# A change to a kernel

A Trainium2 kernel in raw Bass. Each change is traced through the code before it is run; then its result is given, and at the end why.

## The inputs

From the reference program:

~~~python
kernel_name = 'mk_sandwich_d1_jaxref_r8_67650f'
_drawn_inputs = setup_inputs
def setup_inputs(seed: int=0):
    np.random.seed(seed)
    _w = jnp.asarray
    def _L0_attn_setup():
        import jax, jax.numpy as jnp
        import numpy as np
        B, T, C = (4, 512, 256)
        key = jax.random.key(seed)
        k0, k1, k2, k3 = jax.random.split(key, 4)
        s = 0.02
        x = jax.random.normal(k0, (B, T, C), jnp.float32)
        W_act = jax.random.normal(k1, (C, 2 * C), jnp.float32) * s
        W_val = jax.random.normal(k2, (C, C), jnp.float32) * s
        W_rec = jax.random.normal(k3, (C, 2 * C), jnp.float32) * s
        return {'x': x, 'W_act': W_act, 'W_val': W_val, 'W_rec': W_rec}
    _L0_attn_in = _L0_attn_setup()
    def _L0_ffn_setup():
        import jax, jax.numpy as jnp
        import numpy as np
        B, S, H = (2, 64, 256)
        E, I, K = (64, 176, 6)
        NS = 2
        SH_I = I * NS
        key = jax.random.key(seed)
        ks = jax.random.split(key, 6)
        s = 0.02
        return {'hidden_states': jax.random.normal(ks[0], (B, S, H), jnp.float32), 'gate_w': jax.random.normal(ks[1], (E, H), jnp.float32) * s, 'experts_w1': jax.random.normal(ks[2], (E, I, H), jnp.float32) * s, 'experts_w2': jax.random.normal(ks[3], (E, H, I), jnp.float32) * s, 'shared_gate_up': jax.random.normal(ks[4], (2 * SH_I, H), jnp.float32) * s, 'shared_down': jax.random.normal(ks[5], (H, SH_I), jnp.float32) * s}
    _L0_ffn_in = _L0_ffn_setup()
    _d = {'L0_attn_x': _L0_attn_in['x'], 'L0_attn_W_act': _L0_attn_in['W_act'], 'L0_attn_W_val': _L0_attn_in['W_val'], 'L0_attn_W_rec': _L0_attn_in['W_rec'], 'L0_ffn_gate_w': _L0_ffn_in['gate_w'], 'L0_ffn_experts_w1': _L0_ffn_in['experts_w1'], 'L0_ffn_experts_w2': _L0_ffn_in['experts_w2'], 'L0_ffn_shared_gate_up': _L0_ffn_in['shared_gate_up'], 'L0_ffn_shared_down': _L0_ffn_in['shared_down']}
    _x0 = _d['L0_attn_x']
    _d['L0_attn_x'] = jax.random.normal(jax.random.fold_in(jax.random.key(seed), 1), (2, 512, 256), dtype=_x0.dtype)
    del _x0
    return _d
def setup_inputs(seed=0):
    import zlib
    import numpy as np
    out = dict(_drawn_inputs(seed))
    spreads = {}
    factors = {}
    for name, (base, spread) in spreads.items():
        noise = np.random.default_rng([zlib.crc32(name.encode()), seed]).standard_normal(out[name].shape)
        drawn = base * np.exp(spread * noise) if base else spread * noise
        out[name] = jnp.asarray(drawn.astype(out[name].dtype))
    for name, factor in factors.items():
        out[name] = (out[name] * factor).astype(out[name].dtype)
    return out
~~~

## The kernel

This version passes the check below. Parts that the changes do not touch are left out, as marked.

~~~python
from contextlib import ExitStack
import concourse.bass as bass
from concourse import mybir
F32 = mybir.dt.float32
BF16 = mybir.dt.bfloat16
I32 = mybir.dt.int32
U32 = mybir.dt.uint32
ALU = mybir.AluOpType
ACT = mybir.ActivationFunctionType
AX = mybir.AxisListType
P = 128
EPS = 1e-5
TOPK = 6
SLOTS = P
RSQRT_MAGIC = float(0x5F3759DF)
def moe_block(nc, x, w_act, w_rec, w_val, gate, w12, w2b, sgu, sd_a, sd_b, out):
    NTOK, C = x.shape
    NT = NTOK // P
    B = 2
    T = NTOK // B
    TB = T // P
    KC = C // P
    E = gate.shape[2]
    I = (w12.shape[2] - C) // KC
    IR = I - P
    IS = sgu.shape[2] // 2
    SC = [(0, P), (P, P), (2 * P, IS - 2 * P)]
    EPAD = E + 4
    RC = 6
    TRASH = P
    AHEAD = 8
    assert NT == 8 and KC == 2 and B == 2 and E % 8 == 0 and 0 < IR <= 64 and len(SC) == 3
    x_rows = nc.dram_tensor("x_rows", [NTOK + TRASH, C], F32).ap()
    acc_rows = [nc.dram_tensor(f"acc_rows{j}", [NTOK + TRASH, C], F32).ap() for j in range(2)]
    with ExitStack() as ctx:
        def sb(name, shape, dt=F32):
            return ctx.enter_context(nc.sbuf_tensor(name, shape, dt))
        def sem(name):
            return ctx.enter_context(nc.semaphore(name))
        bank = [ctx.enter_context(nc.psum_tensor(f"bank{i}", [P, 512], F32)) for i in range(8)]
        ident = sb("ident", [P, P])
        tri = sb("tri", [P, P], BF16)
        ones = sb("ones", [P, P], BF16)
        slot_no = sb("slot_no", [P, SLOTS, NT], BF16)
        trash_no = sb("trash_no", [P, 1])
        zeros = sb("zeros", [P, C])
# ... lines 47 to 55 left out
        work = sb("work", [P, NT, C])
# ... lines 57 to 59 left out
        Z = zbuf[:, 0:2, :].rearrange("p m (b t) -> p m b t", b=B)
# ... lines 61 to 66 left out
        x2nT = sb("x2nT", [P, KC, NTOK])
# ... lines 68 to 71 left out
        nt0 = sb("nt0", [P, NT])
# ... lines 73 to 76 left out
        left = sb("left", [P, NT, E + 2])
        top8 = sb("top8", [P, NT, 8])
        wsum = sb("wsum", [P, NT])
        wnorm = sb("wnorm", [P, NT])
        cw = sb("cw", [P, NT, E])
        mask = sb("mask", [P, NT, E], BF16)
        rank1 = sb("rank1", [P, EPAD, NT], BF16)
        table = sb("table", [P, EPAD, NT, RC], BF16)
        rmax = sb("rmax", [P, 1])
        over_f = sb("over_f", [1, 1])
        over = sb("over", [1, 1], I32)
        over_cw = left[:, :, 0:E]
        hit = sb("hit", [P, 2, SLOTS, NT], BF16)
        tslice = sb("tslice", [P, 2, NT, RC], BF16)
# ... lines 91 to 94 left out
        w12_sb = sb("w12_sb", [P, 8, w12.shape[2]])
        w2b_sb = sb("w2b_sb", [IR, 8, C])
        xg = sb("xg", [P, 8, C])
        xT = sb("xT", [P, 2, KC, P])
        hS = sb("hS", [P, 2, I])
        hT = sb("hT", [P, 2, 2, P])
        yS = sb("yS", [P, 4, C])
        gsil = work2[:, 0:4, :].rearrange("p (a c) d -> p a (c d)", a=2)
        shared = work2[:, :, :]
        y_sh = sb("y_sh", [P, NT, C])
        ow12 = work[:, 0:3, :].rearrange("p a d -> p (a d)")[:, 0:w12.shape[2]]
        ow2b = work[0:IR, 3, :]
        tab_b, x_b, h_b, hT_b, y_b = bank[5], bank[4], (bank[1], bank[6]), (bank[0], bank[7]), bank[2:4]
        x_in = [sem(f"x_in{b}") for b in range(B)]
        w_in = {n: sem(f"in_{n}") for n in ("wact", "wrec", "wval", "gate", "sgu", "sda", "sdb")}
        consts = sem("consts")
# ... lines 111 to 135 left out
        mask_done = sem("mask_done")
        rank_ps = sem("rank_ps")
        w_hi = sem("w_hi")
        rmax_done = sem("rmax_done")
        rmax_ps = sem("rmax_ps")
        over_done = sem("over_done")
        gu_ps = sem("gu_ps")
        gu_sil = sem("gu_sil")
        gu_mul = sem("gu_mul")
        dn_ps = sem("dn_ps")
        dn_cp = sem("dn_cp")
# ... lines 147 to 153 left out
        paced = sem("paced")
        gath = [sem(f"gath{j}") for j in range(8)]
        wld = [sem(f"wld{j}") for j in range(4)]
        tx_ps = sem("tx_ps")
        xT_done = sem("xT_done")
        h_ps = sem("h_ps")
        h_done = sem("h_done")
        hT_ps = sem("hT_ps")
        hT_done = sem("hT_done")
        y_ps = sem("y_ps")
        y_done = sem("y_done")
        scat = [sem("scat0"), sem("scat1")]
        fin_in = [sem(f"fin_in{j}") for j in range(2)]
        fin_done = sem("fin_done")
        out_done = sem("out_done")
        o_ld = sem("o_ld")
        o_cw = sem("o_cw")
        o_x = sem("o_x")
        o_h_ps = sem("o_h_ps")
        o_h = sem("o_h")
        o_t_ps = sem("o_t_ps")
        o_t = sem("o_t")
        o_y_ps = sem("o_y_ps")
        o_y = sem("o_y")
        HEAD = 10
        LOOPS = (E - 16) // 8
        TAIL = HEAD + 8 * LOOPS
        LAST = E + 1
        def pipeline(engine, step):
            for s in range(-1, HEAD):
                step(0, s)
            with engine.Fori(0, LOOPS) as i:
                for u in range(8):
                    step(i, HEAD + u)
            for s in range(TAIL, LAST + 1):
                step(LOOPS, s - 8 * LOOPS)
        def exists(i, c):
            return not isinstance(i, int) or 0 <= 8 * i + c < E
        def later(i, c, n):
            return not isinstance(i, int) or 8 * i + c >= n
        block = ctx.enter_context(nc.Block())
        @block.sync
        def _(sp):
            xt = x.rearrange("(c p) d -> p c d", p=P)
            for b in range(B):
                sp.dma_start(x_sb[:, TB * b:TB * b + TB, :], xt[:, TB * b:TB * b + TB, :]).then_inc(x_in[b], 16)
            sp.dma_start(wact_sb[:], w_act).then_inc(w_in["wact"], 16)
            sp.dma_start(wrec_sb[:], w_rec).then_inc(w_in["wrec"], 16)
            sp.dma_start(wval_sb[:], w_val).then_inc(w_in["wval"], 16)
            sp.dma_start(gate_sb[:], gate).then_inc(w_in["gate"], 16)
            sp.dma_start(sgu_sb[:], sgu).then_inc(w_in["sgu"], 16)
            sp.dma_start(sda_sb[:], sd_a).then_inc(w_in["sda"], 16)
            sp.dma_start(sdb_sb[:], sd_b).then_inc(w_in["sdb"], 16)
            def load_pair(e, j):
                sp.dma_start(w12_sb[:, 2 * j:2 * j + 2, :],
                             w12[bass.ds(e, 2)].rearrange("e p n -> p e n")).then_inc(wld[j], 16)
                sp.dma_start(w2b_sb[:, 2 * j:2 * j + 2, :],
                             w2b[bass.ds(e, 2)].rearrange("e p n -> p e n")).then_inc(wld[j], 16)
            for j in range(4):
                load_pair(2 * j, j)
            sp.wait_ge(consts, 8)
            sp.dma_start(x_rows[NTOK:NTOK + TRASH, :], zeros[:]).then_inc(xrow_out, 16)
            for j in range(2):
                sp.dma_start(acc_rows[j][NTOK:NTOK + TRASH, :], zeros[:]).then_inc(acc_init[j], 16)
            for c in range(NT):
                sp.dma_start(acc_rows[1][P * c:P * c + P, :], zeros[:]).then_inc(acc_init[1], 16)
            xr = x_rows[0:NTOK, :].rearrange("(c p) d -> p c d", p=P)
            for b in range(B):
                sp.wait_ge(xn_done, NT + TB * (b + 1))
                sp.dma_start(xr[:, TB * b:TB * b + TB, :], x2n[:, TB * b:TB * b + TB, :]).then_inc(xrow_out, 16)
            sp.wait_ge(over_done, 1)
            with sp.If(sp.value_load(over[0:1, 0:1], min_val=0, max_val=1)):
                with sp.Fori(0, E) as e:
                    sp.wait_ge(o_y, e * NT + 1)
                    sp.dma_start(ow12, w12[bass.ds(e, 1)].rearrange("e p n -> p (e n)")).then_inc(o_ld, 16)
                    sp.dma_start(ow2b, w2b[bass.ds(e, 1)].rearrange("e p n -> p (e n)")).then_inc(o_ld, 16)
                sp.wait_ge(o_y, E * NT + 1)
            sp.wait_ge(dn_cp, 4)
            sp.dma_start(acc_rows[0][0:NTOK, :].rearrange("(c p) d -> p c d", p=P), y_sh[:]).then_inc(acc_init[0], 16)
            with sp.Fori(0, E // 8 - 1) as i:
                for j in range(4):
                    sp.wait_ge(y_ps, 8 * i + 2 * j + 2)
                    load_pair(8 * i + 8 + 2 * j, j)
            for j in range(2):
                sp.wait_ge(scat[j], 16 * (E // 2))
            for h in range(2):
                for j, dst in enumerate((work, work2)):
                    sp.dma_start(dst[:, TB * h:TB * h + TB, :],
                                 acc_rows[j][0:NTOK, :].rearrange("(c p) d -> p c d", p=P)[:, TB * h:TB * h + TB, :]
                                 ).then_inc(fin_in[h], 16)
            outv = out.rearrange("(c p) d -> p c d", p=P)
            for h in range(2):
                sp.wait_ge(fin_done, h + 1)
                sp.dma_start(outv[:, TB * h:TB * h + TB, :], work[:, TB * h:TB * h + TB, :]).then_inc(out_done, 16)
            sp.wait_ge(out_done, 32)
        @block.gpsimd
        def _(pool):
            pool.memset(ident[:], 0.0).then_inc(consts, 1)
            pool.wait_ge(consts, 1)
            pool.affine_select(out=ident[:], in_=ident[:], compare_op=ALU.not_equal, fill=1.0, base=0,
                               pattern=[[-1, P]], channel_multiplier=1).then_inc(consts, 1)
            pool.memset(zeros[:], 0.0).then_inc(consts, 1)
            pool.memset(ones[:], 1.0).then_inc(consts, 1)
            pool.wait_ge(consts, 4)
            pool.affine_select(out=tri[:], in_=ones[:], compare_op=ALU.is_gt, fill=0.0, base=0,
                               pattern=[[1, P]], channel_multiplier=-1).then_inc(consts, 1)
            pool.memset(xnT[:, :, :, 0:1], 0.0).then_inc(consts, 1)
            pool.iota(slot_no[:], [[1, SLOTS], [0, NT]], base=1, channel_multiplier=0,
                      allow_small_or_imprecise_dtypes=True).then_inc(consts, 1)
            pool.iota(trash_no[:], [[0, 1]], base=NTOK, channel_multiplier=1,
                      allow_small_or_imprecise_dtypes=True).then_inc(consts, 1)
            pool.memset(table[:, E:EPAD, :, :], 0.0).then_inc(consts, 1)
            pool.memset(rank1[:, E:EPAD, :], 0.0).then_inc(consts, 1)
            pool.iota(table[:, 0:E, :, 0], [[0, E], [P, NT]], base=-NTOK, channel_multiplier=0,
                      allow_small_or_imprecise_dtypes=True).then_inc(consts, 1)
            pool.iota(table[:, 0:E, :, 1], [[0, E], [0, NT]], base=0, channel_multiplier=1,
                      allow_small_or_imprecise_dtypes=True).then_inc(consts, 1)
            pool.memset(prob[:, :, E:E + 2], 2.0).then_inc(consts, 1)
            for k in range(4):
                pool.wait_ge(r_th, k + 1)
                pool.tensor_scalar(r4[:, 2 * k:2 * k + 2, :], r4[:, 2 * k:2 * k + 2, :], 0.0, 1.0,
                                   ALU.max, ALU.add).then_inc(r_one, 1)
            pool.wait_ge(xrow_out, 48)
            pool.wait_ge(acc_init[1], 16 * (NT + 1))
            def await_gather(i, c):
                e = 8 * i + c
                pool.wait_ge(idx_done, 2 * i + c // 4 + 1)
                if later(i, c, 8):
                    pool.wait_ge(tx_ps, e - 7)
            def gather(c):
                pool.indirect_dma_start(xg[:, c % 8, :], None, x_rows, bass.IndirectOffsetOnAxis(
                    ap=gat_idx[:, (c // 4) % 2, c % 4:c % 4 + 1], axis=0)).then_inc(gath[c % 8], 16)
            def await_scatter(i, c):
                e = 8 * i + c
                if later(i, c, 2):
                    pool.wait_ge(scat[c % 2], 64 * i + 16 * (c // 2))
                pool.wait_ge(y_done, e + 1)
            def scatter(c):
                pool.indirect_dma_start(acc_rows[c % 2], bass.IndirectOffsetOnAxis(
                    ap=sca_idx[:, (c // 4) % 2, c % 4:c % 4 + 1], axis=0), yS[:, c % 4, :], None,
                    compute_op=ALU.add).then_inc(scat[c % 2], 16)
            pool.memset(pace[:], 0.0).then_inc(paced, 1)
            for e in range(3):
# ... lines 297 to 299 left out
            def step(i, c):
                if exists(i, c + 4):
                    await_gather(i, c + 4)
                if exists(i, c - 2):
                    await_scatter(i, c - 2)
                if not isinstance(i, int):
                    pool.wait_ge(paced, 8 * i + c - HEAD + 1)
                    pool.tensor_tensor(pace[:, 0:1], trash_no[:], trash_no[:], ALU.add).then_inc(paced, 1)
                if exists(i, c + 4):
                    gather(c + 4)
                if exists(i, c - 2):
                    scatter(c - 2)
            pipeline(pool, step)
        @block.scalar
        def _(act):
# ... lines 315 to 318 left out
            for b in range(B):
                for m in range(2):
                    act.wait_ge(z_ps, 2 * b + m + 1)
                    act.activation(Z[:, m, b, :], bank[4 + 2 * b + m][:], ACT.Tanh, scale=0.5).then_inc(z_act, 1)
            for b in range(B):
                act.wait_ge(z_one, b + 1)
# ... lines 325 to 338 left out
            for b in range(B):
                act.wait_ge(x2T_ps, 2 * b + 2)
                act.activation(x2nT[:, 1, T * b:T * b + T], bank[2 * b + 1][:], ACT.Copy).then_inc(x2T_act, 1)
            act.wait_ge(lg_sub, 1)
            act.activation(prob[:, :, 0:E], prob[:, :, 0:E], ACT.Exp).then_inc(lg_exp, 1)
            for n in range(6):
                rows = SC[n % 3][1]
                act.wait_ge(gu_ps, n + 1)
                if n >= 2:
                    act.wait_ge(gu_mul, n - 1)
                act.activation(gsil[0:rows, n % 2, :], bank[2 * (n % 2)][0:rows, :], ACT.Silu).then_inc(gu_sil, 1)
            for k in range(4):
                act.wait_ge(dn_ps, k + 1)
                act.activation(y_sh[:, 2 * k:2 * k + 2, :], bank[6 + k % 2][:].rearrange("p (c d) -> p c d", c=2),
                               ACT.Copy).then_inc(dn_cp, 1)
            act.wait_ge(over_done, 1)
            with act.If(act.value_load(over[0:1, 0:1], min_val=0, max_val=1)):
                with act.Fori(0, E * NT) as n:
                    act.wait_ge(o_h_ps, n + 1)
                    act.activation(hS[:, 0, :], h_b[0][:, 0:I], ACT.Silu).then_inc(o_h, 1)
            def step(i, c):
                s = 8 * i + c
                if exists(i, c + 1):
                    act.wait_ge(tx_ps, s + 2)
                    if later(i, c, 1):
                        act.wait_ge(h_ps, s)
                    act.activation(xT[:, (c + 1) % 2, :, :], x_b[:, 0:C].rearrange(
                        "p (k t) -> p k t", k=KC), ACT.Copy).then_inc(xT_done, 1)
                if exists(i, c):
                    act.wait_ge(h_ps, s + 1)
                    if later(i, c, 2):
                        act.wait_ge(hT_ps, s - 1)
                    act.activation(hS[:, c % 2, :], h_b[c % 2][:, 0:I], ACT.Silu).then_inc(h_done, 1)
                if exists(i, c - 2):
                    e = s - 2
                    act.wait_ge(y_ps, e + 1)
                    if later(i, c, 6):
                        act.wait_ge(scat[c % 2], 64 * i + 16 * ((c - 6) // 2 + 1))
                    act.wait_ge(kept, 4 * i + 2 * ((c - 2) // 4) + 2)
                    act.activation(yS[:, (c - 2) % 4, :], y_b[c % 2][:, 0:C], ACT.Copy,
                                   scale=sca_w[:, ((c - 2) // 4) % 2, (c - 2) % 4:(c - 2) % 4 + 1]).then_inc(y_done, 1)
            pipeline(act, step)
        @block.tensor
        def _(pe):
            pe.wait_ge(consts, 6)
            for b in range(B):
                pe.wait_ge(xn_done, TB * (b + 1))
                for k in range(KC):
                    for j in range(TB):
                        mm = pe.transpose(bank[2 * b + k][:, P * j:P * j + P],
                                          work[:, TB * b + j, P * k:P * k + P], ident[:])
                    mm.then_inc(xnT_ps, 1)
            pe.wait_ge(w_in["wact"], 16)
            for b in range(B):
                pe.wait_ge(xnT_dve, b + 1)
                pe.wait_ge(xnT_act, b + 1)
                for m in range(2):
                    for k in range(2 * KC):
                        late = k // KC
                        mm = pe.matmul(bank[4 + 2 * b + m][:], wact_sb[:, k, m, :], xnT[:, k % KC, b, late:late + T],
                                       start=(k == 0), stop=(k == 2 * KC - 1))
                    mm.then_inc(z_ps, 1)
            pe.wait_ge(w_in["wrec"], 16)
            for c in range(NT):
# ... lines 403 to 407 left out
                if c % 2:
                    mm.then_inc(r_ps, 1)
            pe.wait_ge(w_in["wval"], 16)
            pe.wait_ge(kv_done, 1)
# ... lines 412 to 431 left out
            for c in range(NT):
                for k in range(KC):
                    mm = pe.matmul(bank[4][:, E * c:E * c + E], x2nT[:, k, P * c:P * c + P], gate_sb[:, k, :],
                                   start=(k == 0), stop=(k == KC - 1))
            mm.then_inc(lg_ps, 1)
            def gate_up(n):
                half, (at, rows) = n // 3, SC[n % 3]
                if n == 0:
                    pe.wait_ge(w_in["sgu"], 16)
                if n >= 2:
                    pe.wait_ge(gu_mul, n - 1)
                for g in range(2):
                    for k in range(KC):
                        mm = pe.matmul(bank[2 * (n % 2) + g][0:rows, :], sgu_sb[:, k, IS * g + at:IS * g + at + rows],
                                       x2nT[:, k, T * half:T * half + T], start=(k == 0), stop=(k == KC - 1))
                mm.then_inc(gu_ps, 1)
            def tables(i, c):
                e = 8 * i + c
                pe.wait_ge(hit_done, 2 * e + 2)
                if c % 4 == 0 and later(i, c, 4):
                    pe.wait_ge(sum_done, 2 * i + c // 4)
                at = RC * (c % 4)
                for t in range(NT):
                    mm = pe.matmul(tab_b[:, at:at + RC], hit[:, c % 2, :, t], tslice[:, c % 2, t, :],
                                   start=(t == 0), stop=(t == NT - 1))
                mm.then_inc(tab_ps, 1)
            gate_up(0)
            pe.wait_ge(mask_done, 1)
            pe.matmul(bank[6][:], tri[:], mask[:].rearrange("p c e -> p (c e)"), start=True, stop=False)
            for t in range(1, NT):
                mm = pe.matmul(bank[6][:, E * t:], ones[:], mask[:, 0:NT - t, :].rearrange("p c e -> p (c e)"),
                               start=False, stop=(t == NT - 1))
            mm.then_inc(rank_ps, 1)
            gate_up(1)
            for e in range(4):
                tables(0, e)
            gate_up(2)
            pe.wait_ge(rmax_done, 1)
            pe.transpose(bank[7][0:1, 0:P], rmax[:], ident[:]).then_inc(rmax_ps, 1)
            for e in range(4, 7):
                tables(0, e)
            for n in range(3, 6):
                gate_up(n)
            pe.wait_ge(w_in["sda"], 16)
            pe.wait_ge(w_in["sdb"], 16)
            pe.wait_ge(gu_mul, 6)
            pe.wait_ge(over_done, 1)
            for c in range(NT):
                if c % 2 == 0 and c >= 4:
                    pe.wait_ge(dn_cp, c // 2 - 1)
                for j, (_, rows) in enumerate(SC):
                    w = sda_sb[:, j, :] if j < 2 else sdb_sb[:]
                    mm = pe.matmul(bank[6 + (c // 2) % 2][:, C * (c % 2):C * (c % 2) + C],
                                   hidT[0:rows, j, P * c:P * c + P], w, start=(j == 0), stop=(j == 2))
                if c % 2:
                    mm.then_inc(dn_ps, 1)
            pe.wait_ge(dn_cp, 4)
            def hidden(dst, xTe, w):
                for k in range(KC):
                    mm = pe.matmul(dst, xTe[:, k, :], w[:, I * k:I * k + I], start=(k == 0), stop=(k == KC - 1))
                return mm
            def turn_hidden(dst, h):
                pe.transpose(dst[:, 0:P], h[:, 0:P], ident[:])
                return pe.transpose(dst[0:IR, P:2 * P], h[:, P:I], ident[:])
            def output(dst, hTe, w, wr):
                pe.matmul(dst, hTe[:, 0, :], w[:, KC * I:KC * I + C], start=True, stop=False)
                return pe.matmul(dst, hTe[0:IR, 1, :], wr, start=False, stop=True)
            with pe.If(pe.value_load(over[0:1, 0:1], min_val=0, max_val=1)):
                with pe.Fori(0, E * NT) as n:
                    pe.wait_ge(o_x, n + 1)
                    hidden(h_b[0][:, 0:I], xT[:, 0], ow12).then_inc(o_h_ps, 1)
                    pe.wait_ge(o_h, n + 1)
                    turn_hidden(hT_b[0][:, 0:2 * P], hS[:, 0]).then_inc(o_t_ps, 1)
                    pe.wait_ge(o_t, n + 1)
                    output(y_b[0][:, 0:C], hT[:, 0], ow12, ow2b).then_inc(o_y_ps, 1)
            def step(i, c):
                s = 8 * i + c
                if exists(i, c + 1):
                    e, u = s + 1, c + 1
                    pe.wait_ge(gath[u % 8], 16 * i + 16 * (u // 8 + 1))
                    if later(i, c, 0):
                        pe.wait_ge(xT_done, s + 1)
                    for k in range(KC):
                        mm = pe.transpose(x_b[:, P * k:P * k + P],
                                          xg[:, u % 8, P * k:P * k + P], ident[:])
                    mm.then_inc(tx_ps, 1)
                if exists(i, c):
                    pe.wait_ge(wld[(c // 2) % 4], 32 * i + 32 * (c // 8 + 1))
                    pe.wait_ge(xT_done, s + 1)
                    if later(i, c, 2):
                        pe.wait_ge(h_done, s - 1)
                    hidden(h_b[c % 2][:, 0:I], xT[:, c % 2], w12_sb[:, c % 8]).then_inc(h_ps, 1)
                if exists(i, c - 1):
                    u = c - 1
                    pe.wait_ge(h_done, s)
                    if later(i, c, 3):
                        pe.wait_ge(hT_done, s - 2)
                    turn_hidden(hT_b[u % 2][:, 0:2 * P], hS[:, u % 2]).then_inc(hT_ps, 1)
                if exists(i, c - 2):
                    u = c - 2
                    pe.wait_ge(hT_done, s - 1)
                    if later(i, c, 4):
                        pe.wait_ge(y_done, s - 3)
                    output(y_b[u % 2][:, 0:C], hT[:, u % 2], w12_sb[:, u % 8], w2b_sb[:, u % 8, :]).then_inc(y_ps, 1)
                if exists(i, c + 8):
                    tables(i, c + 8)
            pipeline(pe, step)
        @block.vector
        def _(dve):
            count = [0]
            def mark(ins):
                count[0] += 1
                ins.then_inc(d, 1)
            def settle():
                dve.wait_ge(d, count[0])
            def link(ins):
                mark(ins)
                settle()
# ... lines 550 to 565 left out
            def normalise(dst, src, c):
                return dve.tensor_scalar(dst, src, mv[:, c, 0:1], rstd[:, c:c + 1], ALU.subtract, ALU.mult)
            for b in range(B):
                dve.wait_ge(x_in[b], 16)
                layer_stats(x_sb, TB * b)
                for c in range(TB * b, TB * b + TB):
                    normalise(work[:, c, :], x_sb[:, c, :], c).then_inc(xn_done, 1)
            for b in range(B):
                dve.wait_ge(xnT_ps, 2 * b + 1)
# ... lines 575 to 590 left out
            def level(first, dist):
                n = (T - 1 - first) // (2 * dist) + 1
                hi = Z[:, :, :, first:T:2 * dist]
                lo = Z[:, :, :, first - dist:T - dist:2 * dist]
                pr = work[:].rearrange("p c d -> p (c d)")[:, 0:4 * n].rearrange("p (m b n) -> p m b n", m=2, b=B)
                pi = work2[:].rearrange("p c d -> p (c d)")[:, 0:4 * n].rearrange("p (m b n) -> p m b n", m=2, b=B)
                mark(dve.tensor_tensor(pr, lo[:, 0:1].to_broadcast([P, 2, B, n]), hi, ALU.mult))
                link(dve.tensor_tensor(pi, lo[:, 1:2].to_broadcast([P, 2, B, n]), hi[:, ::-1], ALU.mult))
                mark(dve.tensor_tensor(hi[:, 0], pr[:, 0], pi[:, 0], ALU.subtract))
                link(dve.tensor_tensor(hi[:, 1], pr[:, 1], pi[:, 1], ALU.add))
# ... lines 601 to 630 left out
            link(dve.tensor_reduce(lmax[:], lg, AX.X, ALU.max))
            dve.wait_ge(consts, 13)
            dve.tensor_tensor(prob[:, :, 0:E], lg, lmax[:].unsqueeze(2).to_broadcast([P, NT, E]),
                              ALU.subtract).then_inc(lg_sub, 1)
            dve.wait_ge(lg_exp, 1)
            for c in range(NT):
# ... lines 637 to 641 left out
            link(dve.tensor_tensor(cw[:], prob[:, :, 0:E], left[:, :, 0:E], ALU.subtract))
            dve.tensor_scalar(mask[:], cw[:], 0.0, None, ALU.is_gt).then_inc(mask_done, 1)
            link(dve.tensor_reduce(wsum[:], cw[:], AX.X, ALU.add))
            link(dve.reciprocal(wnorm[:], wsum[:]))
# ... lines 646 to 651 left out
            def gate_up(n):
                half, rows = n // 3, SC[n % 3][1]
                dve.wait_ge(gu_sil, n + 1)
                dve.tensor_tensor(hidT[0:rows, n % 3, T * half:T * half + T], gsil[0:rows, n % 2, :],
                                  bank[2 * (n % 2) + 1][0:rows, :], ALU.mult).then_inc(gu_mul, 1)
            gate_up(0)
            dve.wait_ge(rank_ps, 1)
            dve.wait_ge(mask_done, 1)
            link(dve.scalar_tensor_tensor(rank1[:, 0:E, :].rearrange("p e c -> p c e"),
                                          bank[6][:].rearrange("p (c e) -> p c e", c=NT), 1.0, mask[:],
                                          ALU.add, ALU.mult))
            link(dve.tensor_scalar(table[:, 0:E, :, 2], rank1[:, 0:E, :], -1.0, 1.0, ALU.mult, ALU.add))
            dve.tensor_reduce(rmax[:], rank1[:, 0:E, :].rearrange("p e c -> p (e c)"), AX.X, ALU.max).then_inc(rmax_done, 1)
            def hits(i, c):
                e = 8 * i + c
                if later(i, c, 2):
                    dve.wait_ge(tab_ps, e - 1)
                dve.tensor_tensor(hit[:, c % 2], rank1[:, bass.ds(e, 1), :].to_broadcast([P, SLOTS, NT]), slot_no[:],
                                  ALU.is_equal).then_inc(hit_done, 1)
                dve.tensor_copy(tslice[:, c % 2], table[:, bass.ds(e, 1)].rearrange("p e c n -> p (e c) n")
                                ).then_inc(hit_done, 1)
            def sums(i, c):
                e, r = 8 * i + c, (c // 4) % 2
                dve.wait_ge(tab_ps, e + 1)
                if later(i, c, 8):
                    dve.wait_ge(tx_ps, e - 7)
                dve.tensor_reduce(slot_sum[:, r], tab_b[:, 0:4 * RC].rearrange(
                    "p (e q n) -> p e q n", e=4, q=2), AX.X, ALU.add).then_inc(sum_done, 1)
                dve.wait_ge(sum_done, 2 * i + c // 4 + 1)
                dve.tensor_scalar(gat_idx[:, r], slot_sum[:, r, :, 0], trash_no[:, 0:1], None, ALU.add
                                  ).then_inc(idx_done, 1)
# ... lines 683 to 686 left out
            for e in range(4, 7):
                hits(0, e)
            gate_up(2)
            dve.wait_ge(rmax_ps, 1)
            link(dve.tensor_reduce(over_f[:], bank[7][0:1, 0:P], AX.X, ALU.max))
            dve.tensor_scalar(over[:], over_f[:], float(SLOTS), None, ALU.is_gt).then_inc(over_done, 1)
            for n in range(3, 6):
                gate_up(n)
            dve.wait_ge(over_done, 1)
            with dve.If(dve.value_load(over[0:1, 0:1], min_val=0, max_val=1)):
                dve.wait_ge(dn_cp, 4)
                dve.scalar_tensor_tensor(over_cw, rank1[:, 0:E, :].rearrange("p e c -> p c e"), float(SLOTS), cw[:],
                                         ALU.is_gt, ALU.mult).then_inc(o_y, 1)
                with dve.Fori(0, E) as e:
                    dve.wait_ge(o_y, e * NT + 1)
                    dve.wait_ge(o_ld, 32 * e + 32)
                    for c in range(NT):
                        n = e * NT + c
                        dve.tensor_copy(xT[:, 0], x2nT[:, :, P * c:P * c + P]).then_inc(o_x, 1)
                        dve.wait_ge(o_t_ps, n + 1)
                        dve.tensor_copy(hT[:, 0].rearrange("p k t -> p (k t)"), hT_b[0][:, 0:2 * P]).then_inc(o_t, 1)
                        dve.wait_ge(o_y_ps, n + 1)
                        dve.scalar_tensor_tensor(y_sh[:, c, :], y_b[0][:, 0:C], over_cw[:, c, bass.ds(e, 1)],
                                                 y_sh[:, c, :], ALU.mult, ALU.add).then_inc(o_y, 1)
                dve.wait_ge(o_y, E * NT + 1)
            def step(i, c):
                s = 8 * i + c
                if exists(i, c + 8):
                    hits(i, c + 8)
                if c % 4 == 1 and exists(i, c - 1):
                    g, r = 2 * i + (c - 1) // 4, ((c - 1) // 4) % 2
                    if later(i, c, 9):
                        for j in range(2):
                            dve.wait_ge(scat[j], 64 * i + 16 * ((c - 7) // 2 + 1))
                        dve.wait_ge(y_done, s - 5)
                    dve.tensor_copy(sca_idx[:, r], gat_idx[:, r]).then_inc(kept, 1)
                    dve.tensor_copy(sca_w[:, r], slot_sum[:, r, :, 1]).then_inc(kept, 1)
                if exists(i, c - 1):
                    dve.wait_ge(hT_ps, s)
                    if later(i, c, 3):
                        dve.wait_ge(y_ps, s - 2)
                    u = (c - 1) % 2
                    dve.tensor_copy(hT[:, u].rearrange("p k t -> p (k t)"), hT_b[u][:, 0:2 * P]
                                    ).then_inc(hT_done, 1)
                if (c + 7) % 4 == 3 and exists(i, c + 7):
                    sums(i, c + 7)
            pipeline(dve, step)
            for h in range(2):
                cs = slice(TB * h, TB * h + TB)
                dve.wait_ge(fin_in[h], 32)
                link(dve.tensor_tensor(work[:, cs, :], work[:, cs, :], work2[:, cs, :], ALU.add))
                layer_stats(work, TB * h)
                for c in range(TB * h, TB * h + TB):
                    mark(normalise(work[:, c, :], work[:, c, :], c))
                settle()
                dve.tensor_tensor(work[:, cs, :], work[:, cs, :], x_sb[:, cs, :], ALU.add).then_inc(fin_done, 1)
def kernel(L0_attn_x, L0_attn_W_act, L0_attn_W_val, L0_attn_W_rec, L0_ffn_gate_w, L0_ffn_experts_w1,
           L0_ffn_experts_w2, L0_ffn_shared_gate_up, L0_ffn_shared_down):
# ... lines 745 to 748 left out
    bx, tx, C = x.shape
    KC = C // P
    E, I, _ = L0_ffn_experts_w1.shape
    IS = L0_ffn_shared_down.shape[1]
    def by_k(w):
        w = np.asarray(w)
        return w.T.reshape(w.shape[1] // P, P, w.shape[0]).transpose(1, 0, 2)
# ... lines 756 to 774 left out
    aps = {n: nc.dram_tensor(n, a.shape, F32, kind="ExternalInput").ap() for n, a in arrays.items()}
    out = nc.dram_tensor("out", (bx * tx, C), F32, kind="ExternalOutput").ap()
# ... lines 777 to 780 left out
~~~

## The check

Each version is built for the chip and then run in the instruction-level simulator with its race detector on. The run must end, and the outputs must be finite and agree with the reference within bounds. A version can fail by a data race, a semaphore race, a deadlock, NaN or inf, wrong values, a read of memory that it has not written, or a refusal by the build. The simulator fills memory that was never written with NaN and refuses most reads of bytes that still belong to an earlier tile.

## Change 1, to the kernel above

~~~diff
--- before.py
+++ after.py
@@ -12,6 +12,7 @@
 EPS = 1e-5
 TOPK = 6
 SLOTS = P
+EXTRA = 4
 RSQRT_MAGIC = float(0x5F3759DF)
 def moe_block(nc, x, w_act, w_rec, w_val, gate, w12, w2b, sgu, sd_a, sd_b, out):
     NTOK, C = x.shape
@@ -25,7 +26,7 @@
     IR = I - P
     IS = sgu.shape[2] // 2
     SC = [(0, P), (P, P), (2 * P, IS - 2 * P)]
-    EPAD = E + 4
+    NB = E + EXTRA
     RC = 6
     TRASH = P
     AHEAD = 8
@@ -80,11 +81,19 @@
         wnorm = sb("wnorm", [P, NT])
         cw = sb("cw", [P, NT, E])
         mask = sb("mask", [P, NT, E], BF16)
-        rank1 = sb("rank1", [P, EPAD, NT], BF16)
-        table = sb("table", [P, EPAD, NT, RC], BF16)
-        rmax = sb("rmax", [P, 1])
-        over_f = sb("over_f", [1, 1])
-        over = sb("over", [1, 1], I32)
+        rank1 = sb("rank1", [P, NB, NT], BF16)
+        table = sb("table", [P, NB, NT, RC], BF16)
+        rank_f = sb("rank_f", [P, NT, E])
+        full = sb("full", [P, E])
+        full_i = sb("full_i", [P, E], I32)
+        upto = sb("upto", [P, E])
+        before = sb("before", [P, E])
+        ext_no = sb("ext_no", [P, EXTRA, E])
+        ext_e = sb("ext_e", [P, EXTRA, E])
+        ext_a = sb("ext_a", [P, EXTRA, E])
+        ext_b = sb("ext_b", [P, EXTRA, E])
+        ext_s = sb("ext_s", [P, 2, EXTRA])
+        ext_i = sb("ext_i", [P, EXTRA + 1], I32)
         over_cw = left[:, :, 0:E]
         hit = sb("hit", [P, 2, SLOTS, NT], BF16)
         tslice = sb("tslice", [P, 2, NT, RC], BF16)
@@ -102,8 +111,7 @@
         gsil = work2[:, 0:4, :].rearrange("p (a c) d -> p a (c d)", a=2)
         shared = work2[:, :, :]
         y_sh = sb("y_sh", [P, NT, C])
-        ow12 = work[:, 0:3, :].rearrange("p a d -> p (a d)")[:, 0:w12.shape[2]]
-        ow2b = work[0:IR, 3, :]
+        ow12, ow2b = w12_sb[:, 0, :], w2b_sb[:, 0, :]
         tab_b, x_b, h_b, hT_b, y_b = bank[5], bank[4], (bank[1], bank[6]), (bank[0], bank[7]), bank[2:4]
         x_in = [sem(f"x_in{b}") for b in range(B)]
         w_in = {n: sem(f"in_{n}") for n in ("wact", "wrec", "wval", "gate", "sgu", "sda", "sdb")}
@@ -136,9 +144,7 @@
         mask_done = sem("mask_done")
         rank_ps = sem("rank_ps")
         w_hi = sem("w_hi")
-        rmax_done = sem("rmax_done")
-        rmax_ps = sem("rmax_ps")
-        over_done = sem("over_done")
+        ext_done = sem("ext_done")
         gu_ps = sem("gu_ps")
         gu_sil = sem("gu_sil")
         gu_mul = sem("gu_mul")
@@ -154,6 +160,7 @@
         paced = sem("paced")
         gath = [sem(f"gath{j}") for j in range(8)]
         wld = [sem(f"wld{j}") for j in range(4)]
+        wld_ext = [sem(f"wld_ext{j}") for j in range(EXTRA)]
         tx_ps = sem("tx_ps")
         xT_done = sem("xT_done")
         h_ps = sem("h_ps")
@@ -176,9 +183,9 @@
         o_y_ps = sem("o_y_ps")
         o_y = sem("o_y")
         HEAD = 10
-        LOOPS = (E - 16) // 8
+        LOOPS = (NB - 8 - HEAD) // 8
         TAIL = HEAD + 8 * LOOPS
-        LAST = E + 1
+        LAST = NB + 1
         def pipeline(engine, step):
             for s in range(-1, HEAD):
                 step(0, s)
@@ -188,7 +195,7 @@
             for s in range(TAIL, LAST + 1):
                 step(LOOPS, s - 8 * LOOPS)
         def exists(i, c):
-            return not isinstance(i, int) or 0 <= 8 * i + c < E
+            return not isinstance(i, int) or 0 <= 8 * i + c < NB
         def later(i, c, n):
             return not isinstance(i, int) or 8 * i + c >= n
         block = ctx.enter_context(nc.Block())
@@ -221,26 +228,30 @@
             for b in range(B):
                 sp.wait_ge(xn_done, NT + TB * (b + 1))
                 sp.dma_start(xr[:, TB * b:TB * b + TB, :], x2n[:, TB * b:TB * b + TB, :]).then_inc(xrow_out, 16)
-            sp.wait_ge(over_done, 1)
-            with sp.If(sp.value_load(over[0:1, 0:1], min_val=0, max_val=1)):
-                with sp.Fori(0, E) as e:
-                    sp.wait_ge(o_y, e * NT + 1)
-                    sp.dma_start(ow12, w12[bass.ds(e, 1)].rearrange("e p n -> p (e n)")).then_inc(o_ld, 16)
-                    sp.dma_start(ow2b, w2b[bass.ds(e, 1)].rearrange("e p n -> p (e n)")).then_inc(o_ld, 16)
-                sp.wait_ge(o_y, E * NT + 1)
             sp.wait_ge(dn_cp, 4)
             sp.dma_start(acc_rows[0][0:NTOK, :].rearrange("(c p) d -> p c d", p=P), y_sh[:]).then_inc(acc_init[0], 16)
             with sp.Fori(0, E // 8 - 1) as i:
                 for j in range(4):
                     sp.wait_ge(y_ps, 8 * i + 2 * j + 2)
                     load_pair(8 * i + 8 + 2 * j, j)
+            sp.wait_ge(ext_done, 1)
+            for n in range(EXTRA):
+                e = sp.value_load(ext_i[0:1, n:n + 1], min_val=0, max_val=E - 1)
+                sp.wait_ge(y_ps, E - 8 + n + 1)
+                sp.dma_start(w12_sb[:, n, :], w12[bass.ds(e, 1)].rearrange("e p n -> p (e n)")).then_inc(wld_ext[n], 16)
+                sp.dma_start(w2b_sb[:, n, :], w2b[bass.ds(e, 1)].rearrange("e p n -> p (e n)")).then_inc(wld_ext[n], 16)
             for j in range(2):
-                sp.wait_ge(scat[j], 16 * (E // 2))
+                sp.wait_ge(scat[j], 16 * (NB // 2))
             for h in range(2):
                 for j, dst in enumerate((work, work2)):
                     sp.dma_start(dst[:, TB * h:TB * h + TB, :],
                                  acc_rows[j][0:NTOK, :].rearrange("(c p) d -> p c d", p=P)[:, TB * h:TB * h + TB, :]
                                  ).then_inc(fin_in[h], 16)
+            with sp.If(sp.value_load(ext_i[0:1, EXTRA:EXTRA + 1], min_val=0, max_val=1)):
+                with sp.Fori(0, E) as e:
+                    sp.wait_ge(o_y, e * NT + 1)
+                    sp.dma_start(ow12, w12[bass.ds(e, 1)].rearrange("e p n -> p (e n)")).then_inc(o_ld, 16)
+                    sp.dma_start(ow2b, w2b[bass.ds(e, 1)].rearrange("e p n -> p (e n)")).then_inc(o_ld, 16)
             outv = out.rearrange("(c p) d -> p c d", p=P)
             for h in range(2):
                 sp.wait_ge(fin_done, h + 1)
@@ -262,13 +273,15 @@
                       allow_small_or_imprecise_dtypes=True).then_inc(consts, 1)
             pool.iota(trash_no[:], [[0, 1]], base=NTOK, channel_multiplier=1,
                       allow_small_or_imprecise_dtypes=True).then_inc(consts, 1)
-            pool.memset(table[:, E:EPAD, :, :], 0.0).then_inc(consts, 1)
-            pool.memset(rank1[:, E:EPAD, :], 0.0).then_inc(consts, 1)
             pool.iota(table[:, 0:E, :, 0], [[0, E], [P, NT]], base=-NTOK, channel_multiplier=0,
                       allow_small_or_imprecise_dtypes=True).then_inc(consts, 1)
             pool.iota(table[:, 0:E, :, 1], [[0, E], [0, NT]], base=0, channel_multiplier=1,
                       allow_small_or_imprecise_dtypes=True).then_inc(consts, 1)
             pool.memset(prob[:, :, E:E + 2], 2.0).then_inc(consts, 1)
+            pool.iota(ext_no[:], [[1, EXTRA], [0, E]], base=0, channel_multiplier=0,
+                      allow_small_or_imprecise_dtypes=True).then_inc(consts, 1)
+            pool.iota(ext_e[:], [[0, EXTRA], [1, E]], base=0, channel_multiplier=0,
+                      allow_small_or_imprecise_dtypes=True).then_inc(consts, 1)
             for k in range(4):
                 pool.wait_ge(r_th, k + 1)
                 pool.tensor_scalar(r4[:, 2 * k:2 * k + 2, :], r4[:, 2 * k:2 * k + 2, :], 0.0, 1.0,
@@ -351,11 +364,8 @@
                 act.wait_ge(dn_ps, k + 1)
                 act.activation(y_sh[:, 2 * k:2 * k + 2, :], bank[6 + k % 2][:].rearrange("p (c d) -> p c d", c=2),
                                ACT.Copy).then_inc(dn_cp, 1)
-            act.wait_ge(over_done, 1)
-            with act.If(act.value_load(over[0:1, 0:1], min_val=0, max_val=1)):
-                with act.Fori(0, E * NT) as n:
-                    act.wait_ge(o_h_ps, n + 1)
-                    act.activation(hS[:, 0, :], h_b[0][:, 0:I], ACT.Silu).then_inc(o_h, 1)
+            act.wait_ge(ext_done, 1)
+            left_over = act.value_load(ext_i[0:1, EXTRA:EXTRA + 1], min_val=0, max_val=1)
             def step(i, c):
                 s = 8 * i + c
                 if exists(i, c + 1):
@@ -378,6 +388,10 @@
                     act.activation(yS[:, (c - 2) % 4, :], y_b[c % 2][:, 0:C], ACT.Copy,
                                    scale=sca_w[:, ((c - 2) // 4) % 2, (c - 2) % 4:(c - 2) % 4 + 1]).then_inc(y_done, 1)
             pipeline(act, step)
+            with act.If(left_over):
+                with act.Fori(0, E * NT) as n:
+                    act.wait_ge(o_h_ps, n + 1)
+                    act.activation(hS[:, 0, :], h_b[0][:, 0:I], ACT.Silu).then_inc(o_h, 1)
         @block.tensor
         def _(pe):
             pe.wait_ge(consts, 6)
@@ -462,12 +476,13 @@
                 mm = pe.matmul(bank[6][:, E * t:], ones[:], mask[:, 0:NT - t, :].rearrange("p c e -> p (c e)"),
                                start=False, stop=(t == NT - 1))
             mm.then_inc(rank_ps, 1)
+            for t in range(NT):
+                mm = pe.matmul(bank[7][:, 0:E], ones[:], mask[:, t, :], start=(t == 0), stop=(t == NT - 1))
+            mm.then_inc(rank_ps, 1)
             gate_up(1)
             for e in range(4):
                 tables(0, e)
             gate_up(2)
-            pe.wait_ge(rmax_done, 1)
-            pe.transpose(bank[7][0:1, 0:P], rmax[:], ident[:]).then_inc(rmax_ps, 1)
             for e in range(4, 7):
                 tables(0, e)
             for n in range(3, 6):
@@ -475,7 +490,7 @@
             pe.wait_ge(w_in["sda"], 16)
             pe.wait_ge(w_in["sdb"], 16)
             pe.wait_ge(gu_mul, 6)
-            pe.wait_ge(over_done, 1)
+            pe.wait_ge(ext_done, 1)
             for c in range(NT):
                 if c % 2 == 0 and c >= 4:
                     pe.wait_ge(dn_cp, c // 2 - 1)
@@ -496,14 +511,7 @@
             def output(dst, hTe, w, wr):
                 pe.matmul(dst, hTe[:, 0, :], w[:, KC * I:KC * I + C], start=True, stop=False)
                 return pe.matmul(dst, hTe[0:IR, 1, :], wr, start=False, stop=True)
-            with pe.If(pe.value_load(over[0:1, 0:1], min_val=0, max_val=1)):
-                with pe.Fori(0, E * NT) as n:
-                    pe.wait_ge(o_x, n + 1)
-                    hidden(h_b[0][:, 0:I], xT[:, 0], ow12).then_inc(o_h_ps, 1)
-                    pe.wait_ge(o_h, n + 1)
-                    turn_hidden(hT_b[0][:, 0:2 * P], hS[:, 0]).then_inc(o_t_ps, 1)
-                    pe.wait_ge(o_t, n + 1)
-                    output(y_b[0][:, 0:C], hT[:, 0], ow12, ow2b).then_inc(o_y_ps, 1)
+            left_over = pe.value_load(ext_i[0:1, EXTRA:EXTRA + 1], min_val=0, max_val=1)
             def step(i, c):
                 s = 8 * i + c
                 if exists(i, c + 1):
@@ -516,7 +524,10 @@
                                           xg[:, u % 8, P * k:P * k + P], ident[:])
                     mm.then_inc(tx_ps, 1)
                 if exists(i, c):
-                    pe.wait_ge(wld[(c // 2) % 4], 32 * i + 32 * (c // 8 + 1))
+                    if isinstance(i, int) and s >= E:
+                        pe.wait_ge(wld_ext[s - E], 32)
+                    else:
+                        pe.wait_ge(wld[(c // 2) % 4], 32 * i + 32 * (c // 8 + 1))
                     pe.wait_ge(xT_done, s + 1)
                     if later(i, c, 2):
                         pe.wait_ge(h_done, s - 1)
@@ -536,6 +547,14 @@
                 if exists(i, c + 8):
                     tables(i, c + 8)
             pipeline(pe, step)
+            with pe.If(left_over):
+                with pe.Fori(0, E * NT) as n:
+                    pe.wait_ge(o_x, n + 1)
+                    hidden(h_b[0][:, 0:I], xT[:, 0], ow12).then_inc(o_h_ps, 1)
+                    pe.wait_ge(o_h, n + 1)
+                    turn_hidden(hT_b[0][:, 0:2 * P], hS[:, 0]).then_inc(o_t_ps, 1)
+                    pe.wait_ge(o_t, n + 1)
+                    output(y_b[0][:, 0:C], hT[:, 0], ow12, ow2b).then_inc(o_y_ps, 1)
         @block.vector
         def _(dve):
             count = [0]
@@ -661,7 +680,6 @@
                                           bank[6][:].rearrange("p (c e) -> p c e", c=NT), 1.0, mask[:],
                                           ALU.add, ALU.mult))
             link(dve.tensor_scalar(table[:, 0:E, :, 2], rank1[:, 0:E, :], -1.0, 1.0, ALU.mult, ALU.add))
-            dve.tensor_reduce(rmax[:], rank1[:, 0:E, :].rearrange("p e c -> p (e c)"), AX.X, ALU.max).then_inc(rmax_done, 1)
             def hits(i, c):
                 e = 8 * i + c
                 if later(i, c, 2):
@@ -687,28 +705,37 @@
             for e in range(4, 7):
                 hits(0, e)
             gate_up(2)
-            dve.wait_ge(rmax_ps, 1)
-            link(dve.tensor_reduce(over_f[:], bank[7][0:1, 0:P], AX.X, ALU.max))
-            dve.tensor_scalar(over[:], over_f[:], float(SLOTS), None, ALU.is_gt).then_inc(over_done, 1)
+            dve.wait_ge(rank_ps, 2)
+            mark(dve.scalar_tensor_tensor(rank_f[:], bank[6][:].rearrange("p (c e) -> p c e", c=NT), 1.0, mask[:],
+                                          ALU.add, ALU.mult))
+            link(dve.tensor_scalar(full_i[:], bank[7][:, 0:E], float(SLOTS - 1), None, ALU.add))
+            link(dve.tensor_scalar(full_i[:], full_i[:], 7, None, ALU.arith_shift_right))
+            link(dve.tensor_scalar(full[:], full_i[:], -1.0, 0.0, ALU.add, ALU.max))
+            link(dve.tensor_tensor_scan(upto[:], full[:], zeros[:, 0:E], 0.0, ALU.add, ALU.add))
+            link(dve.tensor_tensor(before[:], upto[:], full[:], ALU.subtract))
+            shape = [P, EXTRA, E]
+            before_b, upto_b = before[:].unsqueeze(1).to_broadcast(shape), upto[:].unsqueeze(1).to_broadcast(shape)
+            mark(dve.tensor_tensor(ext_a[:], before_b, ext_no[:], ALU.is_le))
+            link(dve.tensor_tensor(ext_b[:], upto_b, ext_no[:], ALU.is_gt))
+            link(dve.tensor_tensor(ext_a[:], ext_a[:], ext_b[:], ALU.mult))
+            link(dve.tensor_tensor(ext_b[:], ext_a[:], ext_e[:], ALU.mult))
+            link(dve.tensor_reduce(ext_s[:, 0, :], ext_b[:], AX.X, ALU.add))
+            link(dve.scalar_tensor_tensor(ext_b[:], before_b, float(NT), ext_no[:], ALU.add, ALU.subtract))
+            link(dve.tensor_tensor(ext_b[:], ext_a[:], ext_b[:], ALU.mult))
+            link(dve.tensor_reduce(ext_s[:, 1, :], ext_b[:], AX.X, ALU.add))
+            link(dve.tensor_scalar(ext_s[:, 1, :], ext_s[:, 1, :], float(SLOTS), -float(NTOK + SLOTS), ALU.mult, ALU.add))
+            mark(dve.tensor_copy(ext_i[:, 0:EXTRA], ext_s[:, 0, :]))
+            link(dve.tensor_scalar(ext_i[:, EXTRA:], upto[:, E - 1:E], float(EXTRA), None, ALU.is_gt))
+            dve.tensor_copy(nt0[:, 0:1], ext_s[:, 0, 0:1]).then_inc(ext_done, 1)
+            for n in range(EXTRA):
+                e = dve.value_load(ext_i[0:1, n:n + 1], min_val=0, max_val=E - 1)
+                mark(dve.tensor_scalar(rank1[:, E + n:E + n + 1, :], rank_f[:, :, bass.ds(e, 1)].rearrange("p c e -> p e c"),
+                                       ext_s[:, 1, n:n + 1], None, ALU.add))
+                link(dve.tensor_copy(table[:, E + n:E + n + 1], table[:, bass.ds(e, 1)]))
+                link(dve.tensor_scalar(table[:, E + n, :, 2], rank1[:, E + n, :], -1.0, 1.0, ALU.mult, ALU.add))
+            left_over = dve.value_load(ext_i[0:1, EXTRA:EXTRA + 1], min_val=0, max_val=1)
             for n in range(3, 6):
                 gate_up(n)
-            dve.wait_ge(over_done, 1)
-            with dve.If(dve.value_load(over[0:1, 0:1], min_val=0, max_val=1)):
-                dve.wait_ge(dn_cp, 4)
-                dve.scalar_tensor_tensor(over_cw, rank1[:, 0:E, :].rearrange("p e c -> p c e"), float(SLOTS), cw[:],
-                                         ALU.is_gt, ALU.mult).then_inc(o_y, 1)
-                with dve.Fori(0, E) as e:
-                    dve.wait_ge(o_y, e * NT + 1)
-                    dve.wait_ge(o_ld, 32 * e + 32)
-                    for c in range(NT):
-                        n = e * NT + c
-                        dve.tensor_copy(xT[:, 0], x2nT[:, :, P * c:P * c + P]).then_inc(o_x, 1)
-                        dve.wait_ge(o_t_ps, n + 1)
-                        dve.tensor_copy(hT[:, 0].rearrange("p k t -> p (k t)"), hT_b[0][:, 0:2 * P]).then_inc(o_t, 1)
-                        dve.wait_ge(o_y_ps, n + 1)
-                        dve.scalar_tensor_tensor(y_sh[:, c, :], y_b[0][:, 0:C], over_cw[:, c, bass.ds(e, 1)],
-                                                 y_sh[:, c, :], ALU.mult, ALU.add).then_inc(o_y, 1)
-                dve.wait_ge(o_y, E * NT + 1)
             def step(i, c):
                 s = 8 * i + c
                 if exists(i, c + 8):
@@ -731,6 +758,28 @@
                 if (c + 7) % 4 == 3 and exists(i, c + 7):
                     sums(i, c + 7)
             pipeline(dve, step)
+            with dve.If(left_over):
+                for h in range(2):
+                    dve.wait_ge(fin_in[h], 32)
+                block_i = left[:, :, 0:E].bitcast(I32)
+                link(dve.tensor_scalar(block_i, rank_f[:], float(SLOTS - 1), None, ALU.add))
+                link(dve.tensor_scalar(block_i, block_i, 7, None, ALU.arith_shift_right))
+                link(dve.tensor_copy(rank_f[:], block_i))
+                link(dve.scalar_tensor_tensor(cw[:], rank_f[:], 1.5, cw[:], ALU.is_gt, ALU.mult))
+                link(dve.tensor_tensor(rank_f[:], rank_f[:], before[:].unsqueeze(1).to_broadcast([P, NT, E]), ALU.add))
+                dve.scalar_tensor_tensor(over_cw, rank_f[:], EXTRA + 1.5, cw[:], ALU.is_gt, ALU.mult).then_inc(o_y, 1)
+                with dve.Fori(0, E) as e:
+                    dve.wait_ge(o_y, e * NT + 1)
+                    dve.wait_ge(o_ld, 32 * e + 32)
+                    for c in range(NT):
+                        n = e * NT + c
+                        dve.tensor_copy(xT[:, 0], x2nT[:, :, P * c:P * c + P]).then_inc(o_x, 1)
+                        dve.wait_ge(o_t_ps, n + 1)
+                        dve.tensor_copy(hT[:, 0].rearrange("p k t -> p (k t)"), hT_b[0][:, 0:2 * P]).then_inc(o_t, 1)
+                        dve.wait_ge(o_y_ps, n + 1)
+                        dve.scalar_tensor_tensor(work[:, c, :], y_b[0][:, 0:C], over_cw[:, c, bass.ds(e, 1)],
+                                                 work[:, c, :], ALU.mult, ALU.add).then_inc(o_y, 1)
+                dve.wait_ge(o_y, E * NT + 1)
             for h in range(2):
                 cs = slice(TB * h, TB * h + TB)
                 dve.wait_ge(fin_in[h], 32)
~~~

### Trace

1. The diff, in order.
- `EXTRA = 4`; `EPAD` becomes `NB = E + EXTRA` = 68.
- `rank1` and `table` are sized by NB. `rank_f`, `full`, `full_i`, `upto`, `before` and the `ext_*` tiles are new; `rmax` and `over` go.
- `ow12`/`ow2b` move to slot 0 of `w12_sb`/`w2b_sb`.
- `ext_done` and `wld_ext` are new. LOOPS, LAST and `exists` use NB.
- SP: the overflow block moves behind the final loads, and four extra weight loads appear.
- Pool: two pad memsets go, two iotas come.
- ACT and PE: overflow loops move after the pipeline. PE adds a count matmul into `bank[7]` and a `wld_ext` wait.
- DVE: the extra-block plan replaces the `rmax` code; the overflow branch moves after the pipeline and adds into `work`.

2. Pipeline bounds. LOOPS = 50 // 8 = 6, as before. The head runs s = -1..9, the loop 10..57, the tail 58..69. In the loop the highest table index is 57 + 8 = 65, below 68. In the tail, s = 59 makes `hits` and `tables` for 67, and s = 60 runs `sums` on 64..67, waiting `tab_ps` 68. `gather` of 64 waits `idx_done` 12 + 4 + 1 = 17, which is the 17th group. Counts meet.

3. `consts`. After eight unchanged increments come table 0 (9), table 1 (10), prob (11), `ext_no` (12) and `ext_e` (13). DVE's `wait_ge(consts, 13)` still means all. The pads of `rank1` and `table` lose their memset; DVE itself writes rows 64..67 before the pipeline, and in the pipeline `hits(64)` first reads them at s = 56. No unwritten read.

4. Is `bank[7]` free, and read in time? The count matmul follows `mask_done` and increments `rank_ps` to 2; DVE waits 2. The next printed PE write to bank 7 or 6 is the down projection, behind `ext_done`, which DVE raises after linked reads of both banks. Earlier users in the unprinted lines lie before the normalised router input that `mask_done` depends on. Nothing printed collides.

5. The plan's arithmetic. (count + 127) >> 7 is the block count; minus 1, clipped at 0, gives extras. The scan accumulates them. For extra n of expert e the shift is 128(before + 8 - n) - 1152 = 128(before - n) - 128. With n = before this is -128, so ranks 129..256 become 1..128. An unused extra gets -1152 and at most -128, so no hit and only trash rows. bf16 is exact for the ranks that hit, and rounding never brings a rank above 256 down into 1..128. The values hold.

6. Operands and ordering of the plan. Only one input of each DVE instruction is in PSUM, as the Trainium skill requires of VectorE. Each same-engine read after write has a `link`, needed because the engine's DRAIN does not make such a read safe. `ext_done` sits on a copy issued after `ext_i` was settled, so the value loads on the other engines see finished bytes.

7. Extra weights. Slot n was last read by expert 56 + n; SP waits `y_ps` 57 + n. PE at s = 64 + n has c % 8 = n and waits `wld_ext[n]` 32, two DMAs of 16. The scatter total is 34 × 16 = 544 per semaphore, matching `16 * (NB // 2)`. Scatter index reuse at s = 65 waits 480 on each, i.e. 60 scatters, covering group 14. This closes.

8. Overflow branch if taken. DVE waits both `fin_in`, so `work` is loaded and all scatters are over. The condition block + before > 5.5, with `cw` already zeroed where block is not above 1.5, selects exactly blocks beyond extra 3. `o_y` reaches 1 + 512 = 513. SP reloads slot 0 only after `o_y`, behind PE's last use. This path looks consistent.

9. Overflow branch if not taken. Does anything after it count on work inside it? `mark` does `count[0] += 1` in Python, at build time, and `settle` emits `dve.wait_ge(d, count[0])`. Inside `with dve.If(left_over):` there are now five `link` calls: two on `block_i`, the copy to `rank_f`, the one on `cw`, and the add of `before`. Let the count before the branch be N. The build advances it to N + 5 whichever way the run goes. After the branch, the first `link(dve.tensor_tensor(work[:, cs, :], ...))` makes the wait N + 6. With the branch skipped, `d` stands at N and gets one increment: N + 1. No printed line compensates, and later increments are behind that wait on DVE's own stream. The starting kernel kept `mark` and `link` out of its conditional and used `o_x`, `o_t`, `o_y` there.

10. Consequence. DVE stops before `fin_done`; SP waits `fin_done` 1 forever; the run does not end. The hang holds whenever `upto[E-1]` is at most 4.

11. Which side do the inputs take? 1024 tokens × 6 over 64 experts average 96 per expert. With near-isotropic tokens, gate norms vary by some 4 percent, spreading the load by about 14, so passing 128 is rare and five extra blocks are unlikely. Correlated attention output could raise that; those lines are unprinted. Four extras also look chosen so that the branch is normally skipped.

12. Space grows by about 7 KiB; the full total cannot be formed from the printed lines. Nothing else suggests a refusal.

13. Weighing. The extra-block logic, banks, weights and final sums trace correctly. The one fault is the build-time count on `d` advanced inside a runtime branch: certain to hang when the branch is skipped, harmless when it is taken. The skipped case is the likely one, so a deadlock at the first final `link` is forecast.

Verdict before the run: it deadlocks (chance of passing: 11 in 100).

### Result

The version deadlocked.

~~~text
DeadlockException: Deadlock detected!
simulate(): machine quiescent with 17 timeline(s) still parked — deadlock:
  core 0 I-277: parked on SemWait { wait: SyncWait { sync_type: semaphore, id: 181, ant_name: Some("fin_done"), wait_mode: sem_ge_imm, wait_value: Some(1), wait_reg: None }, receive_overhead_ns: 0 }
  core 0 I-3249: parked on SemWait { wait: SyncWait { sync_type: semaphore, id: 110, ant_name: Some("d"), wait_mode: sem_ge_imm, wait_value: Some(270), wait_reg: None }, receive_overhead_ns: 7 }
  core 0 I-3340: parked on SemWait { wait: SyncWait { sync_type: semaphore, id: 97, ant_name: Some("barrier_Pool_Activation_PE_DVE_SP_release"), wait_mode: sem_ge_imm, wait_value: Some(1), wait_reg: None }, receive_overhead_ns: 4 }
[cut]
~~~

## Trying a fix

Step 9 found this fault. I-3249 waits for `d` at 270, its N + 6, so the branch was skipped with N = 264 and `d` stops at 265; I-277 is SP's `fin_done` wait. The branch's five links need a semaphore of their own. The message is cut.

~~~diff
--- before.py
+++ after.py
@@ -176,4 +176,5 @@
         o_ld = sem("o_ld")
         o_cw = sem("o_cw")
+        o_rank = sem("o_rank")
         o_x = sem("o_x")
         o_h_ps = sem("o_h_ps")
@@ -763,9 +764,12 @@
                     dve.wait_ge(fin_in[h], 32)
                 block_i = left[:, :, 0:E].bitcast(I32)
-                link(dve.tensor_scalar(block_i, rank_f[:], float(SLOTS - 1), None, ALU.add))
-                link(dve.tensor_scalar(block_i, block_i, 7, None, ALU.arith_shift_right))
-                link(dve.tensor_copy(rank_f[:], block_i))
-                link(dve.scalar_tensor_tensor(cw[:], rank_f[:], 1.5, cw[:], ALU.is_gt, ALU.mult))
-                link(dve.tensor_tensor(rank_f[:], rank_f[:], before[:].unsqueeze(1).to_broadcast([P, NT, E]), ALU.add))
+                def chain(n, ins):
+                    ins.then_inc(o_rank, 1)
+                    dve.wait_ge(o_rank, n)
+                chain(1, dve.tensor_scalar(block_i, rank_f[:], float(SLOTS - 1), None, ALU.add))
+                chain(2, dve.tensor_scalar(block_i, block_i, 7, None, ALU.arith_shift_right))
+                chain(3, dve.tensor_copy(rank_f[:], block_i))
+                chain(4, dve.scalar_tensor_tensor(cw[:], rank_f[:], 1.5, cw[:], ALU.is_gt, ALU.mult))
+                chain(5, dve.tensor_tensor(rank_f[:], rank_f[:], before[:].unsqueeze(1).to_broadcast([P, NT, E]), ALU.add))
                 dve.scalar_tensor_tensor(over_cw, rank_f[:], EXTRA + 1.5, cw[:], ALU.is_gt, ALU.mult).then_inc(o_y, 1)
                 with dve.Fori(0, E) as e:
~~~

No `mark` or `link` remains inside the runtime branch, so the first final `link` waits for N + 1, which its own increment supplies whether the branch runs or not. Taken, the five steps keep their order through `o_rank` at 1 to 5. One more semaphore is used, and ids near 181 leave room below 256. What remains is a fault in the last normalisation or in the values, which the hang hid; the printed arithmetic closes, so that risk is modest. Chance of passing: 88 in 100.

The patched version passed the check.

The run confirms that with the branch skipped, as these inputs have it, the wait on `d` is met and the outputs agree; the patched version was not run on a chip. It did not exercise the chain on `o_rank` in the taken branch, which rests on the code. The patch cures the fault, gives up no overlap and no part of the change, and leaves no other `link` inside a printed branch.

## Why change 1 failed

The rule comes from the code: a wait value that Python counts at build time holds on every run-time path only if each path performs the increments it counts. Before the change the conditional contained no `mark` or `link` and used `o_x`, `o_t` and `o_y`, so `count` and `d` stayed equal. A chip would hang as well, since the Trainium skill's page on debugging hangs lists unsatisfiable semaphore waits as a cause (not run).

The trace in hindsight. The forecast was right, and step 9 decided it; steps 9 and 10 hold. Step 11 left open which side the inputs take and rested on a guess about load spread and on unprinted attention lines. The result settles it: the hang fits only a skipped branch. Step 4 leaned on left-out lines for earlier users of the banks, and step 12 could not form the full space total. The patched version keeps the planning code, weight loads and banks that steps 2 to 7 closed, and passed with them. The taken branch of step 8 was exercised by neither run with these inputs.

To carry over. When instructions move into a run-time `If`, check whether any helper used there advances a Python counter that becomes a wait value after the branch. Compute the semaphore for both the taken and the skipped path.
